# A change to a kernel

A Trainium2 kernel in raw Bass for eight cores. Each change is traced through the code before it is run; then its result is given, and at the end why.

## The inputs

From the reference program:

~~~python
kernel_name = 'mk_prb_d1_jaxref_4096_2be50a'
def setup_inputs(seed: int = 0):
    np.random.seed(seed)
    _w = jnp.asarray
    def _L0_attn_setup():
        import jax, jax.numpy as jnp
        import numpy as np
        IN_FEATURES = 4096
        OUT_FEATURES = 4096
        WEIGHT_SPARSITY = 0.9
        key = jax.random.key(seed)
        kx, kw, km, kb = jax.random.split(key, 4)
        x = jax.random.normal(kx, (4, 2048, IN_FEATURES), dtype=jnp.float32)
        dense_w = jax.random.normal(kw, (OUT_FEATURES, IN_FEATURES), dtype=jnp.float32)
        mask = jax.random.uniform(km, (OUT_FEATURES, IN_FEATURES)) >= WEIGHT_SPARSITY
        weight = dense_w * mask.astype(jnp.float32)
        bias = jax.random.uniform(kb, (OUT_FEATURES,), dtype=jnp.float32)
        return {'x': x, 'weight': weight, 'bias': bias}
    _L0_attn_in = _L0_attn_setup()
    def _L0_ffn_setup():
        import jax, jax.numpy as jnp
        import numpy as np
        B, S, D, I = (4, 2048, 4096, 11008)
        def _dequant_matmul(x, w_int8, scale):
            w = w_int8.astype(x.dtype)
            return jnp.einsum('bsd,od->bso', x, w) * scale
        key = jax.random.key(seed)
        ks = jax.random.split(key, 7)
        x = jax.random.normal(ks[0], (B, S, D), dtype=jnp.float32)
        gate_w = jax.random.randint(ks[1], (I, D), -127, 128, dtype=jnp.int32)
        up_w = jax.random.randint(ks[2], (I, D), -127, 128, dtype=jnp.int32)
        down_w = jax.random.randint(ks[3], (D, I), -127, 128, dtype=jnp.int32)
        gate_s = jax.random.uniform(ks[4], (1,), dtype=jnp.float32) * 0.01 + 0.001
        up_s = jax.random.uniform(ks[5], (1,), dtype=jnp.float32) * 0.01 + 0.001
        down_s = jax.random.uniform(ks[6], (1,), dtype=jnp.float32) * 0.01 + 0.001
        return {'x': x, 'gate_w': gate_w, 'gate_s': gate_s, 'up_w': up_w, 'up_s': up_s, 'down_w': down_w, 'down_s': down_s}
    _L0_ffn_in = _L0_ffn_setup()
    _d = {
        "L0_attn_x": _L0_attn_in["x"],
        "L0_attn_weight": _L0_attn_in["weight"],
        "L0_attn_bias": _L0_attn_in["bias"],
        "L0_ffn_gate_w": _L0_ffn_in["gate_w"],
        "L0_ffn_gate_s": _L0_ffn_in["gate_s"],
        "L0_ffn_up_w": _L0_ffn_in["up_w"],
        "L0_ffn_up_s": _L0_ffn_in["up_s"],
        "L0_ffn_down_w": _L0_ffn_in["down_w"],
        "L0_ffn_down_s": _L0_ffn_in["down_s"],
    }
    _x0 = _d["L0_attn_x"]
    _d["L0_attn_x"] = jax.random.normal(jax.random.fold_in(jax.random.key(seed), 1), (4, 2048, 4096), dtype=_x0.dtype)
    del _x0
    return _d
~~~

## The kernel

This version passes the check below.

~~~python
import numpy as np
import concourse.bass as bass
import concourse.mybir as mybir
from concourse.bass_utils import run_bass_kernel_spmd
from contextlib import ExitStack
F32 = mybir.dt.float32
F16 = mybir.dt.float16
BF16 = mybir.dt.bfloat16
I32 = mybir.dt.int32
AF = mybir.ActivationFunctionType
ALU = mybir.AluOpType
NCORES = 8
NTOK = 1024
HT = 512
D = 4096
DI = 11008
KT = 32
KH = 16
JT = 86
JH = 43
DTP = 16
EPS = 1e-5
HSCALE = 2.0 ** -27
SGMIN = 1e-30
KC = [15, 14, 14]
KC0 = [0, 15, 29]
NGU = 2 * JH
U_DN = NGU + DTP
NU = U_DN + len(KC) * DTP
ORDER = ("P1", "P5", "P6", "P2", "P7", "P3", "P4")
FIRST = [(0, "P1"), (0, "P2"), (0, "P5"), (1, "P1"), (1, "P2"), (1, "P5"), (0, "P3"), (0, "P6"),
         (0, "P7"), (1, "P3"), (1, "P6"), (0, "P4"), (1, "P7"), (1, "P4")]
MM_ORDER = FIRST + [(u, p) for u in range(2, NU) for p in ORDER]
MM = {x: n + 1 for n, x in enumerate(MM_ORDER)}
SM = {(u, p): 4 * u + n + 1 for u in range(NU) for n, p in enumerate(("S1", "S3", "S2", "S4"))}
CP_FIRST = [(0, "z1"), (0, "y1"), (1, "z1"), (1, "y1"), (0, "z2"), (1, "z2")]
CP = {x: n + 1 for n, x in enumerate(
    CP_FIRST + [(u, p) for u in range(2, NGU) for p in ("z1", "y1", "z2")])}
AD_FIRST = [(0, "11"), (1, "11"), (0, "22"), (0, "12"), (1, "22"), (1, "12")]
AD = {x: n + 1 for n, x in enumerate(
    AD_FIRST + [(u, p) for u in range(2, NGU) for p in ("11", "22", "12")])}
SI = {(j, p): 4 * j + n + 1 for j in range(JH) for n, p in enumerate(("11", "22", "12", "21"))}
HB = {(j, p): 4 * j + n + 1 for j in range(JH) for n, p in enumerate(("11", "22", "12", "21"))}
EV = {(u, p): 7 * (u - NGU) + n + 1 for u in range(NGU, NU) for n, p in enumerate(ORDER)}
def kcount(u):
    return KH if u < U_DN else KC[(u - U_DN) // DTP]
def build_program():
    nc = bass.Bass("TRN2", target_bir_lowering=False)
    xf = nc.dram_tensor("xf", [D, NTOK], F32, kind="ExternalInput").ap()
    wt = nc.dram_tensor("wt", [KT, 128, KT, 128], F32, kind="ExternalInput").ap()
    gp = nc.dram_tensor("gp", [JT, 128, KT, 128], I32, kind="ExternalInput").ap()
    up = nc.dram_tensor("up", [JT, 128, KT, 128], I32, kind="ExternalInput").ap()
    dw = nc.dram_tensor("dw", [DTP, 2, 128, 2, JH, 128], I32, kind="ExternalInput").ap()
    bs = nc.dram_tensor("bs", [128, KT], F32, kind="ExternalInput").ap()
    scl = nc.dram_tensor("scl", [128, 3], F32, kind="ExternalInput").ap()
    yt = nc.dram_tensor("yt", [D, NTOK], F32, kind="ExternalOutput").ap()
    yac = nc.dram_tensor("yac", [D, NTOK], F32, kind="Internal").ap()
    hfd = nc.dram_tensor("hfd", [7, 128, JH * HT], F16, kind="Internal").ap()
    es = ExitStack()
    sb = lambda name, shape, dt: es.enter_context(nc.sbuf_tensor(name, shape, dt))
    sem = lambda name: es.enter_context(nc.semaphore(name))
    xform = sb("xform", [128, 7 * KH * HT], F16)
    wraw = sb("wraw", [128, 2 * 2 * KT * 128], F16)
    wsum = sb("wsum", [128, 3 * KH * 128], F16)
    sil = sb("sil", [128, 4 * HT], F32)
    zs = sb("zs", [128, 3 * HT], F32)
    hf = sb("hf", [128, 2 * 7 * HT], F16)
    acc = sb("acc", [128, 2 * 4 * HT], F32)
    mr = sb("mr", [128, 4 * HT], F16)
    bias_sb = sb("bias_sb", [128, KT], F32)
    scl_sb = sb("scl_sb", [128, 16], F32)
    ones = sb("ones", [128, 128], F16)
    eps_sb = sb("eps_sb", [128, 1], F32)
    bank = [es.enter_context(nc.psum_tensor("ps%d" % i, [128, HT], F32)) for i in range(8)]
    sqb = hf[:, :].bitcast(BF16)
    s_cst = sem("s_cst")
    s_x = [sem("s_x%d" % i) for i in range(16)]
    s_top = [sem("s_top0"), sem("s_top1")]
    s_bot = [sem("s_bot0"), sem("s_bot1")]
    s_hst = [sem("s_hst0"), sem("s_hst1")]
    s_hld = [sem("s_hld%d" % i) for i in range(7)]
    s_ald = [sem("s_ald0"), sem("s_ald1")]
    s_ast = [sem("s_ast0"), sem("s_ast1")]
    s_one = sem("s_one")
    s_sq = sem("s_sq")
    s_stat = sem("s_stat")
    s_row = sem("s_row")
    s_ln = sem("s_ln")
    s_r = sem("s_r")
    s_xc = sem("s_xc")
    s_xf = sem("s_xf")
    s_scl = sem("s_scl")
    s_mm = sem("s_mm")
    s_sum = sem("s_sum")
    s_cp = sem("s_cp")
    s_silu = sem("s_silu")
    s_add = sem("s_add")
    s_h = sem("s_h")
    s_form = sem("s_form")
    s_ev = sem("s_ev")
    def quad(u, t, h, n):
        o = (((u % 2) * 2 + t) * 2 + h) * KH * 128
        return wraw[:, o:o + n * 128]
    def quad_k(u, t, h, k):
        o = (((u % 2) * 2 + t) * 2 + h) * KH * 128 + k * 128
        return wraw[:, o:o + 128]
    def wsm(i, n):
        return wsum[:, i * KH * 128:i * KH * 128 + n * 128]
    def wsm_k(i, k):
        return wsum[:, (i * KH + k) * 128:(i * KH + k + 1) * 128]
    def xg(f, k0, n):
        return xform[:, (f * KH + k0) * HT:(f * KH + k0 + n) * HT]
    def zb(u):
        return bank[(u % 2) * 3][:, :]
    def yb(u):
        return bank[(u % 2) * 3 + 1][:, :]
    def wb(u):
        return bank[(u % 2) * 3 + 2][:, :]
    def silt(i):
        return sil[:, i * HT:(i + 1) * HT]
    def zst(u, i):
        return (acc if u % 2 else zs)[:, i * HT:(i + 1) * HT]
    F1, F2, F3, F4, F5, F6, F7 = range(7)
    XQ = [(F1, 0), (F2, 1), (F4, 0), (F3, 1)]
    with es, nc.Block() as blk:
        @blk.sync
        def _(sy):
            sy.dma_start(bias_sb[:, :], bs).then_inc(s_cst, 16)
            sy.dma_start(scl_sb[:, 0:3], scl).then_inc(s_cst, 16)
            for j in range(JH):
                sy.wait_ge(s_form, 4 * (j + 1))
                sl = (j % 2) * 7 * HT
                sy.dma_start(
                    hfd[:, :, j * HT:(j + 1) * HT].rearrange("f p n -> p f n"),
                    hf[:, sl:sl + 7 * HT].rearrange("p (f n) -> p f n", f=7),
                ).then_inc(s_hst[j % 2], 16)
            sy.wait_ge(s_hst[0], 16 * ((JH + 1) // 2))
            sy.wait_ge(s_hst[1], 16 * (JH // 2))
            for c in range(len(KC)):
                ul = U_DN + c * DTP - 1
                k0, kc = KC0[c], KC[c]
                for f, p in ((F1, "P1"), (F5, "P5"), (F6, "P6"), (F2, "P2"), (F7, "P7"), (F3, "P3"), (F4, "P4")):
                    sy.wait_ge(s_mm, MM[ul, p])
                    sy.dma_start(xg(f, 0, kc), hfd[f, :, k0 * HT:(k0 + kc) * HT]).then_inc(s_hld[f], 16)
        @blk.gpsimd
        def _(g):
            def x_load(qi, gq):
                f, kh = XQ[qi]
                th = qi // 2
                r0 = (kh * KH + gq * 4) * 128
                g.dma_start(
                    xg(f, gq * 4, 4).rearrange("p (k n) -> p k n", k=4),
                    xf[r0:r0 + 512, th * HT:(th + 1) * HT].rearrange("(k p) n -> p k n", p=128),
                ).then_inc(s_x[qi * 4 + gq], 16)
            def w_load(u, t):
                o = ((u % 2) * 2 + t) * KT * 128
                dst = wraw[:, o:o + KT * 128]
                if u < NGU:
                    src = (gp, up)[u % 2][u // 2 + JH * t].rearrange("p k m -> p (k m)")
                elif u < U_DN:
                    src = wt[u - NGU + DTP * t].rearrange("p k m -> p (k m)")
                else:
                    c, d = divmod(u - U_DN, DTP)
                    src = dw[d, t][:, :, KC0[c]:KC0[c] + KC[c], :].rearrange("p h k m -> p h (k m)")
                    dst = dst.rearrange("p (h q) -> p h q", h=2)[:, :, 0:KC[c] * 128]
                g.dma_start(dst, src).then_inc((s_top, s_bot)[t][u % 2], 16)
            for gq in range(4):
                x_load(0, gq)
                x_load(1, gq)
            w_load(0, 0)
            for gq in range(4):
                x_load(2, gq)
                x_load(3, gq)
            w_load(0, 1)
            w_load(1, 0)
            w_load(1, 1)
            for u in range(2, NU):
                g.wait_ge(s_mm, MM[u - 2, "P2"])
                g.wait_ge(s_sum, SM[u - 2, "S4"])
                w_load(u, 0)
                g.wait_ge(s_mm, MM[u - 2, "P4"])
                w_load(u, 1)
        @blk.tensor
        def _(t):
            t.wait_ge(s_one, 1)
            for n in range(16):
                th, gq, kh = n // 8, n % 8 // 2, n % 2
                f = XQ[2 * th + kh][0]
                bx, bq = (bank[6], bank[7]) if th == 0 else (bank[3], bank[4])
                t.wait_ge(s_x[(2 * th + kh) * 4 + gq], 16)
                for k in range(4):
                    t.matmul(bx[:, :], ones[:, :], xg(f, gq * 4 + k, 1),
                             start=(n % 8 == 0 and k == 0), stop=(n % 8 == 7 and k == 3))
                t.wait_ge(s_sq, n + 1)
                for k in range(4):
                    o = ((n % 2) * 4 + k) * HT
                    i = t.matmul(bq[:, :], ones[:, :], sqb[:, o:o + HT],
                                 start=(n % 8 == 0 and k == 0), stop=(n % 8 == 7 and k == 3))
                i.then_inc(s_stat, 1)
            for u, p in MM_ORDER:
                n = kcount(u)
                c = (u - U_DN) // DTP
                newx = u >= U_DN and (u - U_DN) % DTP == 0
                def product(out, lhs, f, start, g0=0):
                    for k in range(n):
                        if u == 0 and g0 > 0 and k % 8 == 0:
                            t.wait_ge(s_xf, g0 + k // 8)
                        i = t.matmul(out, lhs(k), xg(f, k, 1), start=(start and k == 0),
                                     stop=(k == n - 1), skip_group_check=True)
                    i.then_inc(s_mm, 1)
                if p == "P1":
                    if 2 <= u < NGU + 2:
                        t.wait_ge(s_add, AD[u - 2, "12"])
                        if u % 2 == 0:
                            t.wait_ge(s_silu, SI[u // 2 - 1, "21"])
                        else:
                            t.wait_ge(s_h, HB[u // 2 - 1, "21"])
                    if u >= NGU + 2:
                        t.wait_ge(s_ev, EV[u - 2, "P4"])
                    t.wait_ge(s_top[u % 2], 16 * (u // 2 + 1))
                    if newx:
                        t.wait_ge(s_hld[F1], 16 * (c + 1))
                    product(zb(u), lambda k: quad_k(u, 0, 0, k), F1, True, 1)
                if p == "P2":
                    if newx:
                        t.wait_ge(s_hld[F2], 16 * (c + 1))
                    product(wb(u), lambda k: quad_k(u, 0, 1, k), F2, True, 3)
                if p == "P5":
                    t.wait_ge(s_sum, SM[u, "S1"])
                    if newx:
                        t.wait_ge(s_hld[F5], 16 * (c + 1))
                    product(yb(u), lambda k: wsm_k(0, k), F5, True, 7)
                if p == "P6":
                    t.wait_ge(s_sum, SM[u, "S2"])
                    if u < NGU:
                        t.wait_ge(s_cp, CP[u, "z1"])
                    else:
                        t.wait_ge(s_ev, EV[u, "P1"])
                    if newx:
                        t.wait_ge(s_hld[F6], 16 * (c + 1))
                    product(zb(u), lambda k: wsm_k(1, k), F6, False, 13)
                if p == "P7":
                    if u < NGU:
                        t.wait_ge(s_cp, CP[u, "z2"])
                    else:
                        t.wait_ge(s_ev, EV[u, "P6"])
                    if newx:
                        t.wait_ge(s_hld[F7], 16 * (c + 1))
                    product(zb(u), lambda k: quad_k(u, 1, 0, k), F7, False)
                if p == "P3":
                    t.wait_ge(s_sum, SM[u, "S4"])
                    if u < NGU:
                        t.wait_ge(s_cp, CP[u, "y1"])
                    else:
                        t.wait_ge(s_ev, EV[u, "P5"])
                    if newx:
                        t.wait_ge(s_hld[F3], 16 * (c + 1))
                    product(yb(u), lambda k: wsm_k(2, k), F3, False, 9)
                if p == "P4":
                    if u < NGU:
                        t.wait_ge(s_add, AD[u, "22"])
                    else:
                        t.wait_ge(s_ev, EV[u, "P7"])
                    if newx:
                        t.wait_ge(s_hld[F4], 16 * (c + 1))
                    product(zb(u), lambda k: quad_k(u, 1, 1, k), F4, False, 15)
        @blk.vector
        def _(v):
            def sum1(u):
                n = kcount(u)
                v.wait_ge(s_bot[u % 2], 16 * (u // 2 + 1))
                if u > 0:
                    v.wait_ge(s_mm, MM[u - 1, "P5"])
                v.tensor_add(wsm(0, n), quad(u, 1, 0, n), quad(u, 1, 1, n)).then_inc(s_sum, 1)
            def sum3(u):
                n = kcount(u)
                v.wait_ge(s_top[u % 2], 16 * (u // 2 + 1))
                v.tensor_sub(quad(u, 1, 0, n), quad(u, 0, 0, n), quad(u, 1, 0, n)).then_inc(s_sum, 1)
            def sum2(u):
                n = kcount(u)
                v.wait_ge(s_sum, SM[u, "S1"])
                if u > 0:
                    v.wait_ge(s_mm, MM[u - 1, "P6"])
                v.tensor_sub(wsm(1, n), wsm(0, n), quad(u, 0, 0, n)).then_inc(s_sum, 1)
            def sum4(u):
                n = kcount(u)
                v.wait_ge(s_sum, SM[u, "S2"])
                if u > 0:
                    v.wait_ge(s_mm, MM[u - 1, "P3"])
                v.tensor_sub(wsm(2, n), quad(u, 0, 1, n), wsm(1, n)).then_inc(s_sum, 1)
            v.memset(eps_sb[:, :], EPS)
            v.memset(ones[:, :], 1.0).then_inc(s_one, 1)
            v.wait_ge(s_cst, 32)
            v.tensor_scalar_mul(scl_sb[:, 3:4], scl_sb[:, 0:1], -1.0).then_inc(s_scl, 1)
            v.tensor_mul(scl_sb[:, 8:9], scl_sb[:, 1:2], scl_sb[:, 2:3])
            v.wait_ge(s_scl, 1)
            v.tensor_max(scl_sb[:, 4:5], scl_sb[:, 0:1], scl_sb[:, 3:4]).then_inc(s_scl, 1)
            v.wait_ge(s_scl, 2)
            v.tensor_scalar_max(scl_sb[:, 5:6], scl_sb[:, 4:5], SGMIN).then_inc(s_scl, 1)
            v.wait_ge(s_scl, 3)
            v.reciprocal(scl_sb[:, 6:7], scl_sb[:, 5:6]).then_inc(s_scl, 1)
            v.tensor_mul(scl_sb[:, 9:10], scl_sb[:, 8:9], scl_sb[:, 5:6]).then_inc(s_scl, 1)
            v.wait_ge(s_scl, 5)
            v.tensor_scalar_mul(scl_sb[:, 7:8], scl_sb[:, 6:7], HSCALE).then_inc(s_scl, 1)
            v.tensor_scalar_mul(scl_sb[:, 10:11], scl_sb[:, 9:10], 1.0 / HSCALE).then_inc(s_scl, 1)
            cu = scl_sb[:, 7:8]
            fd = scl_sb[:, 10:11]
            def square(n):
                th, gq, kh = n // 8, n % 8 // 2, n % 2
                f = XQ[2 * th + kh][0]
                o = (n % 2) * 4 * HT
                v.wait_ge(s_x[(2 * th + kh) * 4 + gq], 16)
                if n >= 2:
                    v.wait_ge(s_stat, n - 1)
                v.tensor_mul(sqb[:, o:o + 4 * HT], xg(f, gq * 4, 4), xg(f, gq * 4, 4)).then_inc(s_sq, 1)
            def rows(th):
                bx, bq = (bank[6], bank[7]) if th == 0 else (bank[3], bank[4])
                v.wait_ge(s_stat, 8 * (th + 1))
                v.tensor_scalar_mul(silt(0), bx[:, :], 1.0 / D).then_inc(s_row, 1)
                v.wait_ge(s_row, 4 * th + 1)
                v.tensor_copy(mr[:, 2 * th * HT:(2 * th + 1) * HT], silt(0)).then_inc(s_row, 1)
                v.tensor_mul(silt(1), silt(0), silt(0)).then_inc(s_row, 1)
                v.wait_ge(s_row, 4 * th + 3)
                v.scalar_tensor_tensor(silt(2), bq[:, :], 1.0 / D, silt(1),
                                       ALU.mult, ALU.subtract).then_inc(s_row, 1)
            def center(th, f, k0):
                x3 = xg(f, k0, 8).rearrange("p (k n) -> p k n", k=8)
                m = mr[:, 2 * th * HT:(2 * th + 1) * HT].unsqueeze(1).broadcast_to([128, 8, HT])
                v.tensor_sub(x3, x3, m).then_inc(s_xc, 1)
            def spread(th, f, k0, nc_):
                x3 = xg(f, k0, 8).rearrange("p (k n) -> p k n", k=8)
                r = mr[:, (2 * th + 1) * HT:(2 * th + 2) * HT].unsqueeze(1).broadcast_to([128, 8, HT])
                v.wait_ge(s_r, th + 1)
                v.wait_ge(s_xc, nc_)
                v.tensor_mul(x3, x3, r).then_inc(s_xf, 1)
            def hfs(j, f):
                o = ((j % 2) * 7 + f) * HT
                return hf[:, o:o + HT]
            def add11(u):
                v.wait_ge(s_mm, MM[u, "P2"])
                v.wait_ge(s_cp, CP[u, "z1"])
                v.tensor_add(zst(u, 0) if u % 2 else silt(0), wb(u), zst(u, 0)).then_inc(s_add, 1)
            def add22(u):
                v.wait_ge(s_mm, MM[u, "P7"])
                v.wait_ge(s_cp, CP[u, "y1"])
                v.tensor_add(zst(u, 1) if u % 2 else silt(3), zb(u), zst(u, 1)).then_inc(s_add, 1)
            def add12(u):
                v.wait_ge(s_mm, MM[u, "P3"])
                v.wait_ge(s_cp, CP[u, "z2"])
                v.tensor_add(zst(u, 2) if u % 2 else silt(1), yb(u), zst(u, 2)).then_inc(s_add, 1)
            def hmul(j, b, f, up_block, gate_block):
                v.wait_ge(s_silu, SI[j, b])
                v.scalar_tensor_tensor(hfs(j, f), up_block, cu, gate_block, ALU.mult, ALU.mult).then_inc(s_h, 1)
            def h11(u):
                if u >= 4:
                    v.wait_ge(s_hst[u // 2 % 2], 16 * (u // 4))
                v.wait_ge(s_add, AD[u, "11"])
                hmul(u // 2, "11", F1, zst(u, 0), silt(0))
            for n in range(8):
                square(n)
            rows(0)
            center(0, F1, 0)
            center(0, F1, 8)
            square(8)
            spread(0, F1, 0, 1)
            square(9)
            spread(0, F1, 8, 2)
            square(10)
            center(0, F2, 0)
            square(11)
            center(0, F2, 8)
            square(12)
            spread(0, F2, 0, 3)
            square(13)
            square(14)
            square(15)
            rows(1)
            spread(0, F2, 8, 4)
            center(1, F4, 0)
            center(1, F4, 8)
            spread(1, F4, 0, 5)
            spread(1, F4, 8, 6)
            for i in range(2):
                v.wait_ge(s_xf, 5 + i)
                v.tensor_sub(xg(F5, 8 * i, 8), xg(F4, 8 * i, 8), xg(F1, 8 * i, 8)).then_inc(s_xf, 1)
            sum1(0)
            center(1, F3, 0)
            center(1, F3, 8)
            spread(1, F3, 0, 7)
            spread(1, F3, 8, 8)
            sum3(0)
            sum2(0)
            add11(0)
            sum4(0)
            for i in range(2):
                v.wait_ge(s_xf, 9 + i)
                v.tensor_sub(xg(F7, 8 * i, 8), xg(F3, 8 * i, 8), xg(F4, 8 * i, 8)).then_inc(s_xf, 1)
            sum1(1)
            for i in range(2):
                v.wait_ge(s_xf, 11 + i)
                v.tensor_add(xg(F6, 8 * i, 8), xg(F7, 8 * i, 8), xg(F1, 8 * i, 8)).then_inc(s_xf, 1)
            add11(1)
            for i in range(2):
                v.wait_ge(s_xf, 13 + i)
                v.tensor_sub(xg(F4, 8 * i, 8), xg(F2, 8 * i, 8), xg(F6, 8 * i, 8)).then_inc(s_xf, 1)
            v.wait_ge(s_scl, 7)
            h11(1)
            sum3(1)
            sum2(1)
            sum4(1)
            add22(0)
            add12(0)
            for u in range(1, NGU):
                j, isup = divmod(u, 2)
                if u > 1:
                    add11(u)
                    if isup:
                        h11(u)
                sum1(u + 1)
                sum3(u + 1)
                add22(u)
                if isup:
                    v.wait_ge(s_add, AD[u, "22"])
                    hmul(j, "22", F3, zst(u, 1), silt(3))
                sum2(u + 1)
                add12(u)
                if isup:
                    v.wait_ge(s_add, AD[u, "12"])
                    hmul(j, "12", F4, zst(u, 2), silt(1))
                sum4(u + 1)
                if isup:
                    v.wait_ge(s_mm, MM[u, "P4"])
                    hmul(j, "21", F2, zb(u), silt(2))
                    v.wait_ge(s_h, HB[j, "12"])
                    v.tensor_sub(hfs(j, F5), hfs(j, F4), hfs(j, F1)).then_inc(s_form, 1)
                    v.tensor_sub(hfs(j, F7), hfs(j, F3), hfs(j, F4)).then_inc(s_form, 1)
                    v.wait_ge(s_form, 4 * j + 2)
                    v.tensor_add(hfs(j, F6), hfs(j, F7), hfs(j, F1)).then_inc(s_form, 1)
                    v.wait_ge(s_form, 4 * j + 3)
                    v.wait_ge(s_h, HB[j, "21"])
                    v.tensor_sub(hfs(j, F4), hfs(j, F2), hfs(j, F6)).then_inc(s_form, 1)
            for u in range(NGU, NU):
                q = u - NGU
                d = q % DTP
                at = u < U_DN
                ac = lambda i: acc[:, ((q % 2) * 4 + i) * HT:((q % 2) * 4 + i + 1) * HT]
                op = ALU.add if at else ALU.mult
                top = bias_sb[:, d:d + 1] if at else fd
                bot = bias_sb[:, DTP + d:DTP + d + 1] if at else fd
                def second(i, ps):
                    if at:
                        v.tensor_add(ac(i), ps, ac(i)).then_inc(s_ev, 1)
                    else:
                        v.scalar_tensor_tensor(ac(i), ps, fd, ac(i), ALU.mult, ALU.add).then_inc(s_ev, 1)
                v.wait_ge(s_mm, MM[u, "P1"])
                v.wait_ge(s_ald[q % 2], 16 * (q // 2 + 1))
                v.scalar_tensor_tensor(ac(0), zb(u), top, ac(0), op, ALU.add).then_inc(s_ev, 1)
                v.wait_ge(s_mm, MM[u, "P5"])
                v.scalar_tensor_tensor(ac(3), yb(u), bot, ac(3), op, ALU.add).then_inc(s_ev, 1)
                v.wait_ge(s_mm, MM[u, "P6"])
                v.scalar_tensor_tensor(ac(1), zb(u), top, ac(1), op, ALU.add).then_inc(s_ev, 1)
                v.wait_ge(s_mm, MM[u, "P2"])
                v.wait_ge(s_ev, EV[u, "P1"])
                second(0, wb(u))
                if u + 1 < NU:
                    sum1(u + 1)
                    sum3(u + 1)
                v.wait_ge(s_mm, MM[u, "P7"])
                v.wait_ge(s_ev, EV[u, "P5"])
                second(3, zb(u))
                if u + 1 < NU:
                    sum2(u + 1)
                v.wait_ge(s_mm, MM[u, "P3"])
                v.wait_ge(s_ev, EV[u, "P6"])
                second(1, yb(u))
                if u + 1 < NU:
                    sum4(u + 1)
                v.wait_ge(s_mm, MM[u, "P4"])
                v.scalar_tensor_tensor(ac(2), zb(u), bot, ac(2), op, ALU.add).then_inc(s_ev, 1)
        @blk.scalar
        def _(s):
            for th in range(2):
                s.wait_ge(s_row, 4 * (th + 1))
                s.activation(silt(3), silt(2), AF.Ln, bias=eps_sb[:, :]).then_inc(s_ln, 1)
                s.wait_ge(s_ln, th + 1)
                s.activation(mr[:, (2 * th + 1) * HT:(2 * th + 2) * HT], silt(3),
                             AF.Exp, scale=-0.5).then_inc(s_r, 1)
            sg = scl_sb[:, 0:1]
            def copy_z1(u):
                s.wait_ge(s_mm, MM[u, "P1"])
                s.copy(zst(u, 0), zb(u)).then_inc(s_cp, 1)
            def copy_y1(u):
                s.wait_ge(s_mm, MM[u, "P5"])
                s.copy(zst(u, 1), yb(u)).then_inc(s_cp, 1)
            def copy_z2(u):
                s.wait_ge(s_mm, MM[u, "P6"])
                s.copy(zst(u, 2), zb(u)).then_inc(s_cp, 1)
            def silu_of(u, b, i):
                s.wait_ge(s_add, AD[u, b])
                s.activation(silt(i), silt(i), AF.Silu, scale=sg).then_inc(s_silu, 1)
            def silu21(u):
                s.wait_ge(s_mm, MM[u, "P4"])
                if u >= 2:
                    s.wait_ge(s_h, HB[u // 2 - 1, "21"])
                s.activation(silt(2), zb(u), AF.Silu, scale=sg).then_inc(s_silu, 1)
            copy_z1(0)
            copy_y1(0)
            copy_z1(1)
            silu_of(0, "11", 0)
            copy_y1(1)
            copy_z2(0)
            silu_of(0, "22", 3)
            silu_of(0, "12", 1)
            copy_z2(1)
            silu21(0)
            for u in range(2, NGU):
                copy_z1(u)
                copy_y1(u)
                copy_z2(u)
                if u % 2 == 0:
                    silu_of(u, "11", 0)
                    silu_of(u, "22", 3)
                    silu_of(u, "12", 1)
                    silu21(u)
            def a_load(q):
                c, d = divmod(q, DTP)
                src = (xf if c == 0 else yac).rearrange("(t d p) n -> d p t n", t=2, p=128)[d]
                o = (q % 2) * 4 * HT
                s.dma_start(acc[:, o:o + 4 * HT].rearrange("p (t n) -> p t n", t=2),
                            src).then_inc(s_ald[q % 2], 16)
            s.wait_ge(s_h, HB[JH - 1, "12"])
            a_load(0)
            a_load(1)
            for q in range(NU - NGU):
                c, d = divmod(q, DTP)
                dst = (yt if c == len(KC) else yac).rearrange("(t d p) n -> d p t n", t=2, p=128)[d]
                o = (q % 2) * 4 * HT
                s.wait_ge(s_ev, 7 * (q + 1))
                s.dma_start(dst, acc[:, o:o + 4 * HT].rearrange("p (t n) -> p t n", t=2)
                            ).then_inc(s_ast[q % 2], 16)
                if q + 2 < NU - NGU:
                    s.wait_ge(s_ast[q % 2], 16 * (q // 2 + 1))
                    a_load(q + 2)
            s.wait_ge(s_ast[0], 16 * ((NU - NGU) // 2))
            s.wait_ge(s_ast[1], 16 * ((NU - NGU) // 2))
    return nc
_NC_CACHE = {}
def _get_program():
    if "nc" not in _NC_CACHE:
        _NC_CACHE["nc"] = build_program()
    return _NC_CACHE["nc"]
def kernel(L0_attn_x, L0_attn_weight, L0_attn_bias, L0_ffn_gate_w, L0_ffn_gate_s,
           L0_ffn_up_w, L0_ffn_up_s, L0_ffn_down_w, L0_ffn_down_s):
    x = np.ascontiguousarray(np.asarray(L0_attn_x, dtype=np.float32).reshape(NCORES * NTOK, D))
    W = np.asarray(L0_attn_weight, dtype=np.float32)
    b = np.asarray(L0_attn_bias, dtype=np.float32)
    G = np.asarray(L0_ffn_gate_w, dtype=np.int32)
    U = np.asarray(L0_ffn_up_w, dtype=np.int32)
    Dw = np.asarray(L0_ffn_down_w, dtype=np.int32)
    wth = np.ascontiguousarray(W.reshape(KT, 128, KT, 128).transpose(0, 3, 2, 1))
    gph = np.ascontiguousarray(G.reshape(JT, 128, KT, 128).transpose(0, 3, 2, 1))
    uph = np.ascontiguousarray(U.reshape(JT, 128, KT, 128).transpose(0, 3, 2, 1))
    dwh = np.ascontiguousarray(
        Dw.reshape(2, DTP, 128, 2, JH, 128).transpose(1, 0, 5, 3, 4, 2))
    bsh = np.ascontiguousarray(b.reshape(KT, 128).T)
    sclh = np.ascontiguousarray(np.broadcast_to(np.stack(
        [np.asarray(L0_ffn_gate_s, np.float32).reshape(()),
         np.asarray(L0_ffn_up_s, np.float32).reshape(()),
         np.asarray(L0_ffn_down_s, np.float32).reshape(())]).reshape(1, 3), (128, 3)))
    nc = _get_program()
    in_maps = []
    for c in range(NCORES):
        xf_c = np.ascontiguousarray(x[c * NTOK:(c + 1) * NTOK, :].T)
        in_maps.append({"xf": xf_c, "wt": wth, "gp": gph, "up": uph,
                        "dw": dwh, "bs": bsh, "scl": sclh})
    res = run_bass_kernel_spmd(nc, in_maps, core_ids=list(range(NCORES)))
    out = np.empty((NCORES * NTOK, D), dtype=np.float32)
    for c in range(NCORES):
        out[c * NTOK:(c + 1) * NTOK, :] = res.results[c]["yt"].T
    return out.reshape(4, 2048, D)
~~~

## The check

Each version is built for the chip and then run in the instruction-level simulator with its race detector on. The run must end, and the outputs must be finite and agree with the reference within bounds. A version can fail by a data race, a semaphore race, a deadlock, NaN or inf, wrong values, a read of memory that it has not written, or a refusal by the build. The simulator fills memory that was never written with NaN and refuses most reads of bytes that still belong to an earlier tile.

## Change 1, to the kernel above

~~~diff
--- before.py
+++ after.py
@@ -28,15 +28,15 @@
 U_DN = NGU + DTP
 NU = U_DN + len(KC) * DTP
 ORDER = ("P1", "P5", "P6", "P2", "P7", "P3", "P4")
-FIRST = [(0, "P1"), (0, "P2"), (0, "P5"), (1, "P1"), (1, "P2"), (1, "P5"), (0, "P3"), (0, "P6"),
-         (0, "P7"), (1, "P3"), (1, "P6"), (0, "P4"), (1, "P7"), (1, "P4")]
+FIRST = [(0, "P1"), (0, "P2"), (0, "P5"), (1, "P1"), (1, "P2"), (1, "P5"), (0, "P6"), (0, "P3"),
+         (0, "P7"), (1, "P6"), (1, "P3"), (1, "P7"), (0, "P4"), (1, "P4")]
 MM_ORDER = FIRST + [(u, p) for u in range(2, NU) for p in ORDER]
 MM = {x: n + 1 for n, x in enumerate(MM_ORDER)}
 SM = {(u, p): 4 * u + n + 1 for u in range(NU) for n, p in enumerate(("S1", "S3", "S2", "S4"))}
 CP_FIRST = [(0, "z1"), (0, "y1"), (1, "z1"), (1, "y1"), (0, "z2"), (1, "z2")]
 CP = {x: n + 1 for n, x in enumerate(
     CP_FIRST + [(u, p) for u in range(2, NGU) for p in ("z1", "y1", "z2")])}
-AD_FIRST = [(0, "11"), (1, "11"), (0, "22"), (0, "12"), (1, "22"), (1, "12")]
+AD_FIRST = [(0, "11"), (1, "11"), (0, "12"), (0, "22"), (1, "22"), (1, "12")]
 AD = {x: n + 1 for n, x in enumerate(
     AD_FIRST + [(u, p) for u in range(2, NGU) for p in ("11", "22", "12")])}
 SI = {(j, p): 4 * j + n + 1 for j in range(JH) for n, p in enumerate(("11", "22", "12", "21"))}
@@ -167,10 +167,10 @@
             for gq in range(4):
                 x_load(0, gq)
                 x_load(1, gq)
-            w_load(0, 0)
             for gq in range(4):
                 x_load(2, gq)
                 x_load(3, gq)
+            w_load(0, 0)
             w_load(0, 1)
             w_load(1, 0)
             w_load(1, 1)
@@ -238,7 +238,7 @@
                         t.wait_ge(s_ev, EV[u, "P1"])
                     if newx:
                         t.wait_ge(s_hld[F6], 16 * (c + 1))
-                    product(zb(u), lambda k: wsm_k(1, k), F6, False, 13)
+                    product(zb(u), lambda k: wsm_k(1, k), F6, False, 11)
                 if p == "P7":
                     if u < NGU:
                         t.wait_ge(s_cp, CP[u, "z2"])
@@ -246,7 +246,7 @@
                         t.wait_ge(s_ev, EV[u, "P6"])
                     if newx:
                         t.wait_ge(s_hld[F7], 16 * (c + 1))
-                    product(zb(u), lambda k: quad_k(u, 1, 0, k), F7, False)
+                    product(zb(u), lambda k: quad_k(u, 1, 0, k), F7, False, 13)
                 if p == "P3":
                     t.wait_ge(s_sum, SM[u, "S4"])
                     if u < NGU:
@@ -305,14 +305,6 @@
             v.tensor_scalar_mul(scl_sb[:, 10:11], scl_sb[:, 9:10], 1.0 / HSCALE).then_inc(s_scl, 1)
             cu = scl_sb[:, 7:8]
             fd = scl_sb[:, 10:11]
-            def square(n):
-                th, gq, kh = n // 8, n % 8 // 2, n % 2
-                f = XQ[2 * th + kh][0]
-                o = (n % 2) * 4 * HT
-                v.wait_ge(s_x[(2 * th + kh) * 4 + gq], 16)
-                if n >= 2:
-                    v.wait_ge(s_stat, n - 1)
-                v.tensor_mul(sqb[:, o:o + 4 * HT], xg(f, gq * 4, 4), xg(f, gq * 4, 4)).then_inc(s_sq, 1)
             def rows(th):
                 bx, bq = (bank[6], bank[7]) if th == 0 else (bank[3], bank[4])
                 v.wait_ge(s_stat, 8 * (th + 1))
@@ -356,26 +348,16 @@
                     v.wait_ge(s_hst[u // 2 % 2], 16 * (u // 4))
                 v.wait_ge(s_add, AD[u, "11"])
                 hmul(u // 2, "11", F1, zst(u, 0), silt(0))
-            for n in range(8):
-                square(n)
             rows(0)
             center(0, F1, 0)
             center(0, F1, 8)
-            square(8)
             spread(0, F1, 0, 1)
-            square(9)
             spread(0, F1, 8, 2)
-            square(10)
             center(0, F2, 0)
-            square(11)
             center(0, F2, 8)
-            square(12)
             spread(0, F2, 0, 3)
-            square(13)
-            square(14)
-            square(15)
+            spread(0, F2, 8, 4)
             rows(1)
-            spread(0, F2, 8, 4)
             center(1, F4, 0)
             center(1, F4, 8)
             spread(1, F4, 0, 5)
@@ -388,28 +370,27 @@
             center(1, F3, 8)
             spread(1, F3, 0, 7)
             spread(1, F3, 8, 8)
+            sum1(1)
             sum3(0)
             sum2(0)
-            add11(0)
-            sum4(0)
             for i in range(2):
                 v.wait_ge(s_xf, 9 + i)
+                v.tensor_sub(xg(F6, 8 * i, 8), xg(F3, 8 * i, 8), xg(F5, 8 * i, 8)).then_inc(s_xf, 1)
+            sum4(0)
+            add11(0)
+            for i in range(2):
                 v.tensor_sub(xg(F7, 8 * i, 8), xg(F3, 8 * i, 8), xg(F4, 8 * i, 8)).then_inc(s_xf, 1)
-            sum1(1)
-            for i in range(2):
-                v.wait_ge(s_xf, 11 + i)
-                v.tensor_add(xg(F6, 8 * i, 8), xg(F7, 8 * i, 8), xg(F1, 8 * i, 8)).then_inc(s_xf, 1)
             add11(1)
+            sum3(1)
+            sum2(1)
+            sum4(1)
+            add12(0)
             for i in range(2):
                 v.wait_ge(s_xf, 13 + i)
                 v.tensor_sub(xg(F4, 8 * i, 8), xg(F2, 8 * i, 8), xg(F6, 8 * i, 8)).then_inc(s_xf, 1)
+            add22(0)
             v.wait_ge(s_scl, 7)
             h11(1)
-            sum3(1)
-            sum2(1)
-            sum4(1)
-            add22(0)
-            add12(0)
             for u in range(1, NGU):
                 j, isup = divmod(u, 2)
                 if u > 1:
@@ -479,12 +460,26 @@
                 v.scalar_tensor_tensor(ac(2), zb(u), bot, ac(2), op, ALU.add).then_inc(s_ev, 1)
         @blk.scalar
         def _(s):
-            for th in range(2):
+            def square(n):
+                th, gq, kh = n // 8, n % 8 // 2, n % 2
+                f = XQ[2 * th + kh][0]
+                o = (n % 2) * 4 * HT
+                s.wait_ge(s_x[(2 * th + kh) * 4 + gq], 16)
+                if n >= 2:
+                    s.wait_ge(s_stat, n - 1)
+                s.activation(sqb[:, o:o + 4 * HT], xg(f, gq * 4, 4), AF.Square).then_inc(s_sq, 1)
+            def rstd(th):
                 s.wait_ge(s_row, 4 * (th + 1))
                 s.activation(silt(3), silt(2), AF.Ln, bias=eps_sb[:, :]).then_inc(s_ln, 1)
                 s.wait_ge(s_ln, th + 1)
                 s.activation(mr[:, (2 * th + 1) * HT:(2 * th + 2) * HT], silt(3),
                              AF.Exp, scale=-0.5).then_inc(s_r, 1)
+            for n in range(9):
+                square(n)
+            rstd(0)
+            for n in range(9, 16):
+                square(n)
+            rstd(1)
             sg = scl_sb[:, 0:1]
             def copy_z1(u):
                 s.wait_ge(s_mm, MM[u, "P1"])
@@ -509,9 +504,9 @@
             silu_of(0, "11", 0)
             copy_y1(1)
             copy_z2(0)
+            copy_z2(1)
             silu_of(0, "22", 3)
             silu_of(0, "12", 1)
-            copy_z2(1)
             silu21(0)
             for u in range(2, NGU):
                 copy_z1(u)
~~~

### Trace

1. The hunks, in order.
   - `FIRST` (unit 0 runs P6 before P3, P7(1) before P4(0)) and `AD_FIRST` (add12 before add22 for unit 0) renumber `MM` and `AD`.
   - `w_load(0, 0)` moves after all `x_load` calls on gpsimd.
   - P6 waits for `s_xf` 11 instead of 13, and P7 gains 13.
   - `square` moves from vector (`tensor_mul`) to scalar (`AF.Square`). It touches `sqb`, `s_sq`, `s_stat`.
   - The vector prologue is reordered: `spread(0, F2, 8, 4)` precedes `rows(1)`, `sum1(1)` precedes `sum3(0)`, F6 is formed from F3 and F5 before F7, and the add and sum calls move.
   - On scalar `rstd(0)` sits between `square(8)` and `square(9)`, and `copy_z2(1)` moves before the silus.

2. Does `AD` match the issue order? Vector now issues add11(0), add11(1), add12(0), add22(0), then in the loop add22(1), add12(1). The table gives 1, 2, 3, 4, 5, 6 for the same sequence. `CP` lists z1(0), y1(0), z1(1), y1(1), z2(0), z2(1), and scalar issues exactly that. Both agree.

3. Are the `s_xf` thresholds right? In order, F1 gives 1 and 2, F2 gives 3 and 4, F4 gives 5 and 6, F5 gives 7 and 8, F3 gives 9 and 10, F6 gives 11 and 12, F7 gives 13 and 14, final F4 gives 15 and 16. The products wait from 1 (P1), 3 (P2), 7 (P5), 9 (P3), 11 (P6), 13 (P7), 15 (P4). All agree. Values: F3 - F5 = F3 - F4 + F1, which equals the old F7 + F1. The F6 loop waits for 9 and 10, so F3 has landed; F5 at 8 is earlier. The F7 loop has no wait of its own, but 10 was already reached for F3 and F4. The last loop waits 13 and 14 before overwriting F4, after both F7 reads. These close.

4. Does moving the squares expose a buffer? `square(n)` on scalar waits for its `s_x` at 16 and, from n = 2, for `s_stat` n - 1, so the `sqb` half used by n - 2 has been consumed. Square 8 waits for 7; `rstd(0)` waits `s_row` 4, which vector reaches from `s_stat` 8, needing squares 0 to 7 only. Square 9 waits for 8, square 15 for 14. No cycle appears. `center(0, F1, 0)` writes F1 in place only after `rows(0)` waited for `s_stat` 8, which follows every square and matmul reading that half. `rows(1)` rewrites `silt(2)` after `spread` waited `s_r` 1, so the Ln of `rstd(0)` is past. Banks 6 and 7 are read while PE writes 3 and 4. ScalarE may write bf16 in SBUF. This hunk holds.

5. Moving `w_load(0, 0)` only delays it; P1 still waits `s_top[0]` at 16.

6. What does `s_sum` count? `SM[u, p]` is 4u + 1 for S1, + 2 for S3, + 3 for S2, + 4 for S4, and its line is unchanged. The new issue order is sum1(0), sum1(1), sum3(0), sum2(0), sum4(0), sum3(1), sum2(1), sum4(1). The values reached are 1, 2, 3, 4, 5, 6, 7, 8. So value 3, meant for S2 of unit 0, is now reached by sum3(0); value 4, meant for S4, by sum2(0); value 5, meant for S1 of unit 1, by sum4(0).

7. Which tensor reads lean on those numbers? P6(0) waits for `s_sum` 3, one step early, yet its inner wait `s_xf` 11 is raised by the F6 subtraction, issued behind sum2(0) on vector. The passing code leans on such a later increment too: `scl_sb[:, 8:9]` is written with no increment and is read after `s_scl` 3. P3(0) waits for 4, which sum2(0) reaches before sum4(0) writes `wsm(2)`; but P5(1) precedes it in `FIRST` and waits for `SM[1, "S1"]` = 5, after sum4(0). The tensor side survives by accident.

8. Is sum4(0) ordered behind sum2(0)? It reads `wsm(1, n)`, written by sum2(0), and waits `SM[0, "S2"]` = 3. Sum3(0) already satisfies that. Between them are two F6 subtractions waiting on `s_xf` 9 and 10, both raised before sum2(0). No wait covers sum2(0)'s completion. The Trainium skill's VectorE page says that the drain between ops does not make a same-engine read after write safe and that a semaphore is needed; an intervening op removed the staleness in its measurement, but no order by semaphore exists here.

9. Which slot does sum1(1) write? `wsm(0, n)` has no unit in its offset: columns 0 to 2047 of `wsum`, the same bytes for every unit. Its guards are `s_bot[1]` at 16 and `s_mm` at `MM[0, "P5"]` = 3. These protect the tensor read of P5(0), but not a later vector read. The next user is sum2(0): `v.tensor_sub(wsm(1, n), wsm(0, n), quad(u, 0, 0, n))`, waiting `SM[0, "S1"]` = 1 (already true from sum1(0)). Since u = 0, no `s_mm` wait is added.

10. Does anything order sum1(1)'s write before sum2(0)'s read? The only instruction between is sum3(0), which waits `s_top[0]` and carries no wait on `s_sum` 2. So the read of columns 0 to 2047 follows an unwaited write of the same columns by the same engine. The vector code elsewhere puts a wait before exactly such reads, as in `sum2` itself and `rows`. Even executed strictly in order, sum2(0) would take the bottom-left plus bottom-right sum of unit 1 in place of unit 0's. S2 and S4 of unit 0 would be wrong, and with them the P6 and P3 products of unit 0, feeding blocks of h.

11. Is there a hang before this? Sum1(1) needs P5(0), which needs `s_sum` 1 and `s_xf` 7 and 8, both raised earlier on vector. P5(1) needs 5, raised by sum4(0), which waits on no tensor work of unit 1. No cycle is visible. Later units use `SM` normally: after sum4(1) the count is 8, matching the table again.

12. Ranking. The wrong operand of sum2(0) is certain on every schedule, but would show only at the final comparison. The unordered write by sum1(1) and read by sum2(0) on `wsum`, with the same kind of pair from sum2(0) to sum4(0), lies in the prologue and would be met first by the detector. The forecast is a data race, with wrong values behind it.

Verdict before the run: it fails with a data race (chance of passing: 3 in 100).

### Result

The version failed with a data race.

~~~text
RaceCondition: Single-core race (core 0)
READ(wsum) without proper synchronization with prior op WRITE(wsum) which is DVE instruction #38, but this READ is only synchronized with DVE instructions through #35.
Prior Instruction I-18883 : DVE TensorTensor out=[dt.float16@wsum_set:[[6144, 128], [1, 2048]]] in=[dt.float16@wraw_set+12288:[[16384, 128], [1, 2048]], dt.float16@wraw_set+14336:[[16384, 128], [1, 2048]]] op=AluOpType.add  update:S[s_sum]++1
Current Instruction I-18887 : DVE TensorTensor out=[dt.float16@wsum_set+2048:[[6144, 128], [1, 2048]]] in=[dt.float16@wsum_set:[[6144, 128], [1, 2048]], dt.float16@wraw_set:[[16384, 128], [1, 2048]]] op=AluOpType.subtract  update:S[s_sum]++1
~~~

## Trying a fix

Steps 9 and 10 found it: I-18883, DVE #38, is sum1(1) writing columns 0 to 2047 of wsum; I-18887 is sum2(0) reading them, synchronized only through #35. The repair puts sum1(1) behind sum4(0), which also restores step 6's SM counts and so step 8's wait.

~~~diff
--- before.py
+++ after.py
@@ -371,5 +371,4 @@
             spread(1, F3, 0, 7)
             spread(1, F3, 8, 8)
-            sum1(1)
             sum3(0)
             sum2(0)
@@ -378,4 +377,5 @@
                 v.tensor_sub(xg(F6, 8 * i, 8), xg(F3, 8 * i, 8), xg(F5, 8 * i, 8)).then_inc(s_xf, 1)
             sum4(0)
+            sum1(1)
             add11(0)
             for i in range(2):
~~~

The s_sum order becomes S1, S3, S2, S4 of unit 0, then unit 1's, as SM states. sum2(0) reads its own sum, and sum4(0) waits for sum2(0) before sum1(1) rewrites the slot. P5(1) still gets 5, without a cycle, since sum1(1) needs only P5(0) and its load. The residual risk is a hidden fault among the moved squares and adds, or fp16 rounding of F6; neither looks likely. Chance of passing: 90 in 100.

The patched version passed the check.

The run confirms that the reordered version passes the check; the patched version was not run on a chip. The patch cures the fault: `sum1(1)` now follows `sum4(0)`, whose wait for 3 again names `sum2(0)`. It gives up only the early issue of `sum1(1)` and keeps `sum4(0)` behind the F6 subtractions. The moved squares and adds passed with the rest and were not tested alone.

## Why change 1 failed

The rule, from the message and the Trainium skill's VectorE page, is that a read after write on VectorE needs a wait or an explicit drain between the two; a place in the queue is not enough.

Before the change, `sum1(1)` was issued after `sum4(0)`. `sum2(0)` therefore read the slot while it still held unit 0's sum, and its wait for `SM[0, "S1"]` named the last write there.

A chip would likely be harmed (not run): in order, `sum2(0)` takes unit 1's sum, and the page found that an intervening op removes staleness.

The trace in hindsight. The forecast was right. Step 10 decided it. Step 1: "`copy_z2(1)` moves before the silus" is false; `silu_of(0, "11", 0)` still precedes it. Step 12: "certain on every schedule" does not fit its own unordered pair, since a read ahead of the write would get unit 0's sum; wrong values were not run.

To carry over. When a producer moves earlier on its engine, check whether its scratch slot is indexed by unit, who still has to read the old contents, and whether counted waits still name the instruction they were numbered for.
